# A change to a kernel

A Trainium2 kernel in raw Bass. Each change is traced through the code before it is run; then its result is given, and at the end why.

## The inputs

From the reference program:

~~~python
kernel_name = 'mk_hybrid_d1_jaxref_r8_d9f480'
~~~

The reference program's inputs, by name, type and shape:

~~~text
L0_attn_a_x: float32 [1, 2048, 128]
L0_attn_a_W_Q: float32 [128, 128]
L0_attn_a_W_K: float32 [128, 128]
L0_attn_a_W_V: float32 [128, 128]
L0_attn_a_W_O: float32 [128, 128]
L0_attn_b_w_qkv: float32 [384, 128]
L0_attn_b_w_out: float32 [128, 128]
L0_ffn_W_r: float32 [128, 128]
L0_ffn_W_k: float32 [128, 128]
L0_ffn_W_v: float32 [128, 128]
L0_ffn_mu_r: float32 [128]
L0_ffn_mu_k: float32 [128]
~~~

## The kernel

This version passes the check below. Parts that the changes do not touch are left out, as marked.

~~~python
from contextlib import ExitStack
from collections import namedtuple
from itertools import zip_longest
from math import factorial, floor
import numpy as np
import concourse.bass as bass
from concourse import mybir
F32 = mybir.dt.float32
BF16 = mybir.dt.bfloat16
F32R = mybir.dt.float32r
I32 = mybir.dt.int32
ALU = mybir.AluOpType
ACT = mybir.ActivationFunctionType
AX = mybir.AxisListType
P = 128
T = 2048
D = 128
H = 16
HD = D // H
TILES = T // P
CH = 512
NCH = T // CH
TPC = CH // P
G = H // 4
PAIRS = H // 2
EPS = 1e-5
HALVES = 2
PRODUCTS = HALVES * HALVES
POS_ROWS = 4
CONST_ROWS = POS_ROWS + HALVES
STRIDE, PROD_ROW, SHIFT_ROW = 8, 4, 56
SIDE = 64
BOUND = 30.0
SHIFT = -32.0
UNDERFLOW = 104.0
FAR_GROUPS = 2
LOG2_E, LN2_HIGH, LN2_LOW = 1.4426950408889634, 0.693359375, -2.12194440054690583e-4
TO_INTEGER = 1.5 * 2.0 ** 23
LEAST = -87.0
V1 = HD + 1
WARM_UP = 1
KEEP = 4
W_Q, W_K, W_V, W_O, W_R, W_KK, W_VV, W_QKV, W_OUT, MU_R, MU_K = (
    0, 128, 256, 384, 512, 640, 768, 896, 1280, 1408, 1409)
N_W = 1410
W_FIRST = W_O
C_ID, C_SAME, C_TRI, C_BLK, C_HM, C_CQ, C_SQ, C_CK, C_SK = 0, 128, 256, 384, 512, 528, 656, 784, 912
N_C = 1040
C_FIRST = C_BLK
B_ID, B_TRI = 0, 128
N_B = 256
def program(nc, x_in, w_in, c_in, cb_in, krow_in, qrow_in, out):
    with ExitStack() as ctx:
        def sb(name, shape, dt):
            return ctx.enter_context(nc.sbuf_tensor(name, shape, dt))
        def sem(name):
            return ctx.enter_context(nc.semaphore(name))
        ps = ctx.enter_context(nc.psum_tensor("ps", [P, 8, CH], F32))
        probs = sb("probs", [P, 3 * 4 * CH], F32)
        x = sb("x", [P, TILES, D], F32)
        vaug = sb("vaug", [P, TILES, H * V1], F32)
        ot = sb("ot", [P, CH], F32)
        o_inv = sb("o_inv", [P, 4 * TPC], F32)
        att = sb("att", [P, NCH * CH], F32)
        w = sb("w", [P, N_W], F32)
        cs = sb("cs", [P, N_C], F32)
        cb = sb("cb", [P, N_B], BF16)
        stats = sb("stats", [P, NCH, TPC, 6], F32)
        mv = sb("mv", [P, NCH, TPC, 2], F32)
        veps = sb("veps", [P, NCH, TPC], F32)
        rstd = sb("rstd", [P, NCH, TPC], F32)
        negmean = sb("negmean", [P, NCH, TPC], F32)
        shift_by = sb("shift_by", [P, NCH, TPC], F32)
        neghalf = sb("neghalf", [P, TPC], F32)
        gram = sb("gram", [P, 3, P], F32)
        fourth = sb("fourth", [P, 1], F32)
        largest = sb("largest", [1, 1], F32)
        flag = sb("flag", [1, 1], I32)
        warm = sb("warm", [P, 2], F32)
        far = sb("far", [P, (NCH - 1) * FAR_GROUPS, 4 * TPC, V1], F32)
        summed = sb("summed", [P, 4 * TPC, V1], F32)
        negmax = sb("negmax", [P, H * TILES], F32)
        omu = sb("omu", [P, 2], F32)
        rden = sb("rden", [P, TILES * H], F32)
        parts_last = sb("parts_last", [P, 2, HALVES, CH], F32)
        with ExitStack() as rows:
            def row_tensor(name):
                return rows.enter_context(nc.sbuf_tensor(name, [P, PAIRS, CH], F32R))
            qr = [row_tensor(f"qr{n}") for n in range(NCH)]
            kr = [row_tensor(f"kr{n}") for n in range(NCH - 1)]
            with nc.sbuf_tensor("parts_mid", [P, 2, 2, HALVES, CH], F32) as parts_mid:
                pass
            kr.append(row_tensor(f"kr{NCH - 1}"))
        parts = [[att[:, 0:CH], att[:, 3 * CH:4 * CH]], [att[:, CH:2 * CH], att[:, 2 * CH:3 * CH]]]
        parts = [parts] + [[[z[:, m, i, :] for i in range(HALVES)] for m in range(2)] for z in (parts_mid[:, 0], parts_mid[:, 1], parts_last)]
        scr = sb("scr", [P, 16 * T], F32)
        xt_a = probs[:, 0:T]
        xh_a = probs[:, T:2 * T]
        xt_f = scr[:, 2 * T:3 * T + 1]
        area = [scr[:, T * i:T * (i + 1)] for i in range(2)] + [scr[:, T * i + 8:T * (i + 1) + 8] for i in range(3, 14)]
        (att_t, xh, prev_r, mix_rt, mix_k, relu_k, kact, gate_r, spare, xt_b, q_tmp, qft, prev_k) = area
        k_rot, k_exp, k_relu, k_feat = gate_r, spare, relu_k, kact
        q_rot, q_exp, q_relu, q_feat = prev_r, prev_k, mix_rt, mix_k
        heads_out = mix_k
        k_tmp = att_t
        vb = scr[:, 14 * T + 8:14 * T + 8 + TILES * (D + 1)].rearrange("p (t n) -> p t n", t=TILES)
        kvb = scr[:, 15 * T + CH:15 * T + CH + D + H]
        w_mu = negmax[:, :].rearrange("p (i n) -> p i n", i=2)
        nmt = probs[:, 0:2 * P].rearrange("p (a q) -> p a q", a=2)
        far_x, far_n, far_p, far_probs = (probs[:, 2 * CH * i:2 * CH * (i + 1)].rearrange("p (h q) -> p h q", h=2) for i in range(1, 5))
        far_ot = probs[:, 10 * CH:11 * CH]
        nmp = probs[:, 2 * P:6 * P].rearrange("p (a i q) -> p a i q", a=2, i=HALVES)
        kc = nc.dram_tensor("kc", [NCH, 2, PAIRS, CONST_ROWS, CH], F32, kind="Internal").ap()
        qc = nc.dram_tensor("qc", [NCH, 2, PAIRS, CONST_ROWS, CH], F32, kind="Internal").ap()
        ms = nc.dram_tensor("ms", [2, P, HALVES, P], F32, kind="Internal").ap()
        def sems(names):
            return [sem(s) for s in names.split()]
        x_loaded = [sem(f"x_loaded{n}") for n in range(NCH)]
        x_again = [sem(f"x_again{n}") for n in range(NCH)]
        rows_loaded = [[[sem(f"{m}_rows_loaded{n}_{side}") for side in range(2)] for m in "qk"] for n in range(NCH)]
        const_loaded = [[sem(f"{m}_const_loaded{n}") for m in "qk"] for n in range(NCH)]
        const_copied = [sem(f"const_copied{n}") for n in range(2)]
        first_zeroed, half_zeroed, zeroed = sems("first_zeroed half_zeroed zeroed")
        w_loaded, w_rest, c_loaded, c_rest, cb_loaded, stored = sems("w_loaded w_rest c_loaded c_rest cb_loaded stored")
        ln1_ready = [sem(f"ln1_ready{n}") for n in range(NCH)]
        pool_ready, dve_step = sems("pool_ready dve_step")
        ln_var, ln_rstd, ln_shift, xh_ready, xt_psum, xt_ready = (
            [sem(f"{s}{i}") for i in range(4)] for s in ("ln_var", "ln_rstd", "ln_shift", "xh_ready", "xt_psum", "xt_ready"))
        qk_psum, v_psum, hi_ready, parts_ready, vaug_ready = sems("qk_psum v_psum hi_ready parts_ready vaug_ready")
        v_ready = [sem(f"v_ready{i}") for i in range(2)]
        gram_psum, gram_ready, turns_psum, fourth_ready, bound_psum, flag_ready, branched = sems(
            "gram_psum gram_ready turns_psum fourth_ready bound_psum flag_ready branched")
        g_scores, g_max, g_turned, g_parts, g_stored, g_rows, g_step = sems(
            "g_scores g_max g_turned g_parts g_stored g_rows g_step")
        far_scores, far_exp, far_sums, far_turned, far_kept = sems("far_scores far_exp far_sums far_turned far_kept")
        s_done, exp_done, mask_done, pv_done, ot_ready, o_recip, o_norm = sems(
            "s_done exp_done mask_done pv_done ot_ready o_recip o_norm")
        att_ready, y_psum, y_added = sems("att_ready y_psum y_added")
        mu_ready, shifted, mixed, fk_psum, fr_psum, relu_ready, gate_ready, kact_ready, fv_psum, f_added = sems(
            "mu_ready shifted mixed fk_psum fr_psum relu_ready gate_ready kact_ready fv_psum f_added")
        bq_psum, bk_psum, bv_psum, rot_parts_q, rot_parts_k, bv_ready, rot_ready, rot_last, feat_act, feat_ready, qft_psum, qft_ready, kv_psum, kv_ready = sems(
            "bq_psum bk_psum bv_psum rot_parts_q rot_parts_k bv_ready rot_ready rot_last feat_act feat_ready qft_psum qft_ready kv_psum kv_ready")
        n_psum, n_ready, nt_psum, nt_ready, y2_psum, y2_added = sems("n_psum n_ready nt_psum nt_ready y2_psum y2_added")
        ident = cs[:, C_ID:C_ID + P]
        block = ctx.enter_context(nc.Block())
        def live(c, pair, kb):
            reach = floor((2 * BOUND + UNDERFLOW) * 2.0 ** (pair + 1)) + 1
            return max(0, P * kb - CH * c), min(CH, P * (kb + 1) - 1 + reach - CH * c)
        def pair_blocks(c, pair):
            diagonal = [(TPC * c + j, *live(c, pair, TPC * c + j)) for j in range(TPC)]
            diagonal[0] = (TPC * c, 0, CH)
            full = [(kb, *live(c, pair, kb)) for kb in range(TPC * c) if live(c, pair, kb)[1] > 0]
            if not full:
                return diagonal
            mixed_in = min(TPC - 1, len(full))
            order = [b for pair_of in zip(diagonal, full[:mixed_in]) for b in pair_of]
            return order + diagonal[mixed_in:] + full[mixed_in:]
        def far_blocks(c, pair):
            near = {kb: w1 for kb, _, w1 in pair_blocks(c, pair)}
            return [(kb, near.get(kb, 0)) for kb in range(TPC * (c + 1)) if near.get(kb, 0) < CH]
        Unit = namedtuple("Unit", "c g i lane n last blocks masked step masks")
        ORDER = ((1, 1), (1, 2), (1, 3), (0, 0), (0, 1), (0, 2), (0, 3), (1, 0), (2, 1), (2, 2), (2, 3), (2, 0), (3, 1), (3, 2), (3, 0), (3, 3))
        def units_of(group, lane):
            c, g = group
            both = list(zip_longest(*(pair_blocks(c, 2 * g + u) for u in range(2))))
            return [(c, g, i, lane, i == len(both) - 1, blocks) for i, blocks in enumerate(both)]
        plan = []
        for k, group in enumerate(ORDER):
            units = units_of(group, k % 2)
            for c, g, i, lane, last, blocks in units:
                diagonal = all(b and b[0] >= TPC * c for b in blocks)
                steps_before, masks_before = (plan[-1].step + sum(b is not None for b in plan[-1].blocks),
                                              plan[-1].masks + plan[-1].masked) if plan else (0, 0)
                plan.append(Unit(c, g, i, lane, len(plan), last, blocks, diagonal, steps_before, masks_before))
        ends = [unit for unit in plan if unit.last]
        place = {(unit.c, unit.g): k for k, unit in enumerate(ends)}
        TURN, SCALE = 1, 2
        X_BACK = 8
        DONE_AT, TAKEN_AT = 8, 9
        ASIDE = {9: (0, 0), 10: (0, 1), 12: (0, 2), 13: (1, 0), 14: (1, 1), 15: (1, 2)}
        ASIDES = 3
        assert all(ends[k].i >= TAKEN_AT for k in ASIDE)
        assert all(b.n - a.n >= SCALE for a, b in zip(ends, ends[1:]))
        STEPS = plan[-1].step + sum(b is not None for b in plan[-1].blocks)
        def step_of(unit, u):
            return unit.step + (u if unit.blocks[0] else 0)
        def steps_with(unit):
            return unit.step + sum(b is not None for b in unit.blocks)
        def in_x(unit):
            return unit.n % 4 == 1 and place[unit.c, unit.g] < X_BACK
        def probs_slot(unit):
            i = unit.n
            if in_x(unit):
                return x[:, :, :].rearrange("p t d -> p (t d)").rearrange("p (h q) -> p h q", h=4)
            if i % 4 == 1:
                return parts_last[:, :, :, :].rearrange("p m i q -> p (m i) q")
            k = (0, 0, 1, 2)[i % 4]
            return probs[:, k * 4 * CH:(k + 1) * 4 * CH].rearrange("p (h q) -> p h q", h=4)
        def at_least(eng, s, count):
            if count > 0:
                eng.wait_ge(s, count)
        def cols(n):
            return slice(CH * n, CH * (n + 1))
        def tiles(n):
            return slice(TPC * n, TPC * (n + 1))
        def ln_apply(engine, waits, l, n, dst):
            waits.wait_ge(ln_rstd[l], n + 1)
            for j in range(TPC):
                ins = engine.tensor_scalar(dst[:, P * j:P * (j + 1)], x[:, TPC * n + j, :], negmean[:, n, j:j + 1],
                                           rstd[:, n, j:j + 1], ALU.add, ALU.mult)
            ins.then_inc(xh_ready[l] if l != LN1 else ln1_ready[n], 1)
        def each(*stages):
            for stage in stages:
                for n in range(NCH):
                    stage(n)
        def in_turn(*stages):
            for n in range(NCH + len(stages) - 1):
                for i, stage in enumerate(stages):
                    if stage and 0 <= n - i < NCH:
                        stage(n - i)
        def but_first(stage):
            return lambda n: stage(n) if n else None
        def trail(first, second):
            for n in range(NCH + 1):
                if n < NCH:
                    first(n)
                if n:
                    second(n - 1)
        def low(n):
            return n
        def high(n):
            return 4 + n
        LN1, LN2, LN3, LN4 = range(4)
        ROW_LOADS = 16 * PRODUCTS
        CONST_LOADS = 16 * 2 * 2
        ZEROED = {(1, 1): 1, (0, 0): 2, (2, 1): 3, (2, 0): 4, (3, 0): 5, (3, 1): 6}
        @block.sync
        def _(sp):
            xd = x_in.rearrange("(t p) d -> p t d", p=P)
            def load_x(n):
                sp.dma_start(x[:, tiles(n), :], xd[:, tiles(n), :]).then_inc(x_loaded[n], 16)
            def wait_zeroed(n, m, sides):
                if (n, m) == (0, 1):
                    sp.wait_ge(first_zeroed, 1)
                elif (n, m) == (1, 0):
                    for side in sides:
                        sp.wait_ge(*((first_zeroed, 2), (half_zeroed, 1))[side])
                else:
                    sp.wait_ge(zeroed, ZEROED[n, m])
            def constant_rows(n, m):
                dst, src = ((qr, qc), (kr, kc))[m]
                sp.wait_ge(const_copied[0 if (n, m) in FIRST else 1], 48)
                wait_zeroed(n, m, (0, 1))
                for s in range(2):
                    for a, rows in ((0, slice(0, POS_ROWS)), (SHIFT_ROW, slice(POS_ROWS, CONST_ROWS))):
                        a += SIDE * s
                        sp.dma_start(dst[n][a:a + rows.stop - rows.start, :, :].bitcast(F32),
                                     src[n, s, :, rows].rearrange("j r t -> r j t")).then_inc(const_loaded[n][m], 16)
            def product_rows(n, m, side):
                dst, order = ((qr, (0, 1, 0, 1)), (kr, (0, 0, 1, 1)))[m]
                wait_zeroed(n, m, (side,))
                for i, ready in enumerate((hi_ready, parts_ready)):
                    sp.wait_ge(ready, 2 * n + m + 1)
                    for r in range(PRODUCTS):
                        if order[r] == i:
                            sp.dma_start(dst[n][PROD_ROW + r:P:STRIDE, PAIRS // 2 * side:PAIRS // 2 * (side + 1), :].bitcast(F32),
                                         parts[n][m][i][SIDE * side:SIDE * (side + 1), :]).then_inc(rows_loaded[n][m][side], 16)
            def copy_constants(i, a, b, m):
                dst, src = ((qc, qrow_in), (kc, krow_in))[m]
                sp.dma_start(dst[a:b].rearrange("n s j r t -> (n s j) (r t)"),
                             src[a:b].rearrange("n j t -> (n j) t")).then_inc(const_copied[i], 16)
            FIRST = ((0, 1), (1, 0), (1, 1))
            load_x(0)
            sp.dma_start(w[:, 0:W_FIRST], w_in[:, 0:W_FIRST]).then_inc(w_loaded, 16)
            sp.dma_start(cs[:, 0:C_FIRST], c_in[:, 0:C_FIRST]).then_inc(c_loaded, 16)
            load_x(1)
            for n, m in FIRST:
                copy_constants(0, n, n + 1, m)
            for n in range(2, NCH):
                load_x(n)
            sp.dma_start(cb[:, :], cb_in.bitcast(BF16)).then_inc(cb_loaded, 16)
            for n, m in FIRST:
                constant_rows(n, m)
            for n, m in FIRST:
                product_rows(n, m, 0)
            sp.wait_ge(branched, 1)
            for n, m in FIRST:
                product_rows(n, m, 1)
            copy_constants(1, 0, 1, 0)
            copy_constants(1, 2, NCH, 0)
            copy_constants(1, 2, NCH, 1)
            for n, m in ((0, 0), (2, 0), (2, 1)):
                constant_rows(n, m)
                for side in range(2):
                    product_rows(n, m, side)
            sp.dma_start(cs[:, C_FIRST:N_C], c_in[:, C_FIRST:N_C]).then_inc(c_rest, 16)
            sp.dma_start(w[:, W_FIRST:N_W], w_in[:, W_FIRST:N_W]).then_inc(w_rest, 16)
            for m in range(2):
                constant_rows(NCH - 1, m)
                for side in range(2):
                    product_rows(NCH - 1, m, side)
            sp.wait_ge(flag_ready, 1)
            small = sp.value_load(flag[0:1, 0:1], min_val=0, max_val=1)
            with sp.If(small == 0):
                for n in range(NCH):
                    sp.wait_ge(const_loaded[n][0], CONST_LOADS)
                sp.wait_ge(g_parts, 2)
                sp.dma_start(ms.rearrange("a p i q -> p a (i q)"), nmp.rearrange("p a i q -> p a (i q)")).then_inc(g_stored, 16)
                sp.wait_ge(g_stored, 16)
                for s in range(2):
# ... lines 311 to 327 left out
            def rstd_of(l, n):
                pool.wait_ge(ln_var[l], n + 1)
                nc.gpsimd.tensor_tensor(rstd[:, n], veps[:, n], neghalf[:], ALU.pow).then_inc(ln_rstd[l], 1)
            def shift_of(l, n):
                rstd_of(l, n)
                pool.wait_ge(ln_rstd[l], n + 1)
                nc.gpsimd.tensor_tensor(shift_by[:, n], negmean[:, n], rstd[:, n], ALU.mult).then_inc(ln_shift[l], 1)
            def shift(f, n):
                pool.wait_ge(xt_ready[(LN2, LN4)[f]], n + 1)
                nc.gpsimd.tensor_scalar(prev_r[:, cols(n)], xt_f[:, cols(n)], omu[:, 0:1], 0.0, ALU.mult, ALU.add).then_inc(shifted, 1)
            def turned_qk(n):
                for s, (a, b) in enumerate(((q_rot, q_tmp), (k_rot, k_tmp))):
                    pool.wait_ge((rot_parts_q, rot_parts_k)[s], n + 1)
                    nc.gpsimd.tensor_tensor(a[:, cols(n)], a[:, cols(n)], b[:, cols(n)], ALU.add).then_inc(rot_ready, 1)
# ... lines 342 to 363 left out
        def _(act):
# ... lines 365 to 369 left out
            def turned(psum, ready, n, bank, dst):
                act.wait_ge(psum, n + 1)
                nc.scalar.copy(dst, ps[:, bank, :]).then_inc(ready, 1)
            def take_high(n, s):
                act.wait_ge(qk_psum, 2 * n + s + 1)
                nc.scalar.activation(parts[n][s][0].bitcast(F32R), ps[:, 4 + 2 * s + n % 2, :], ACT.Copy,
                                     scale=(float(HD) ** -0.5, 1.0)[s]).then_inc(hi_ready, 1)
            def take_xt(n):
                turned(xt_psum[LN1], xt_ready[LN1], n, 0, xt_a[:, cols(n)])
            def take_values(n):
                act.wait_ge(v_psum, n + 1)
                act.wait_ge(vaug_ready, 1)
                nc.scalar.copy(vaug[:, tiles(n), 0:H * V1].rearrange("p t (h v) -> p t h v", h=H)[:, :, :, 0:HD],
                               ps[:, 2 + n % 2, :].rearrange("p (t h v) -> p t h v", t=TPC, h=H)).then_inc(v_ready[n % 2], 1)
# ... lines 384 to 394 left out
            def exps(unit):
                slot = probs_slot(unit)
                act.wait_ge(pv_done, unit.n + 1)
                if unit.n == min(other.n for other in plan if other.n % 4 == 1 and not in_x(other)):
                    for m in range(2):
                        for side in range(2):
# ... lines 401 to 410 left out
            def ln_act(l, n):
                act.wait_ge(ln_shift[l], 1 if l == LN2 else n + 1)
                for j in range(TPC):
                    t = TPC * n + j
                    ins = nc.scalar.activation(xh[:, P * t:P * (t + 1)], x[:, t, :], ACT.Identity,
                                               bias=shift_by[:, n, j:j + 1], scale=rstd[:, n, j:j + 1])
                ins.then_inc(xh_ready[l], 1)
            def load_table(f):
                nc.scalar.activation(warm[:, 0:1], neghalf[:, 0:1], f)
            def relu(f, n):
                act.wait_ge(fk_psum, NCH * f + n + 1)
                nc.scalar.activation(relu_k[:, cols(n)], ps[:, high(n), :], ACT.Relu).then_inc(relu_ready, 1)
            def gate(f, n):
                act.wait_ge(fr_psum, NCH * f + n + 1)
                nc.scalar.activation(gate_r[:, cols(n)], ps[:, low(n), :], ACT.Sigmoid).then_inc(gate_ready, 1)
            def take_v(n):
                act.wait_ge(bv_psum, n + 1)
                nc.scalar.copy(vb[:, tiles(n), 0:D], ps[:, high(n), :].rearrange("p (t d) -> p t d", t=TPC)).then_inc(bv_ready, 1)
            def feature_parts(s, n):
                src, e, r = ((q_rot, q_exp, q_relu), (k_rot, k_exp, k_relu))[s]
                act.wait_ge(*((rot_ready, 2 * n + s + 1) if n < NCH - 1 else (rot_last, s + 1)))
                nc.scalar.activation(e[:, cols(n)], src[:, cols(n)], ACT.Exp).then_inc(feat_act, 1)
                nc.scalar.activation(r[:, cols(n)], src[:, cols(n)], ACT.Relu).then_inc(feat_act, 1)
            def turned_f(f, n):
                l = (LN2, LN4)[f]
                turned(xt_psum[l], xt_ready[l], n, low(n), xt_f[:, 1 + CH * n:1 + CH * (n + 1)])
            def turned_b(n):
                turned(xt_psum[LN3], xt_ready[LN3], n, low(n), xt_b[:, cols(n)])
# ... lines 439 to 456 left out
            turned_b(3)
            trail(lambda n: [feature_parts(s, n) for s in range(2)], take_v)
            each(lambda n: turned(qft_psum, qft_ready, n, low(n), qft[:, cols(n)]),
                 lambda n: turned(nt_psum, nt_ready, n, low(n), att_t[:, cols(n)]))
            load_table(ACT.Sigmoid)
            in_turn(lambda n: ln_act(LN4, n), lambda n: turned_f(1, n), lambda n: relu(1, n), lambda n: gate(1, n))
        @block.vector
        def _(dve):
            steps = [0]
            def then(ins):
                steps[0] += 1
                ins.then_inc(dve_step, 1)
                dve.wait_ge(dve_step, steps[0])
            def ln_stats(l, n):
                for j in range(TPC):
                    steps[0] += 1
                    nc.vector.bn_stats(stats[:, n, j, :], x[:, TPC * n + j, :]).then_inc(dve_step, 1)
                for j in range(TPC):
                    dve.wait_ge(dve_step, steps[0] - TPC + 1 + j)
                    ins = nc.vector.bn_aggr(mv[:, n, j, :], stats[:, n, j, :])
                then(ins)
                nc.vector.tensor_scalar(negmean[:, n], mv[:, n, :, 0], -1.0, None, ALU.mult)
                nc.vector.tensor_scalar(veps[:, n], mv[:, n, :, 1], EPS, None, ALU.add).then_inc(ln_var[l], 1)
            def ln1_stats(n):
                dve.wait_ge(x_loaded[n], 16)
                ln_stats(LN1, n)
            def ln1_apply(n):
                if n % 2 == 0:
                    ln_apply(nc.vector, dve, LN1, n, xh_a[:, cols(n)])
            def low_half(n, s):
                dve.wait_ge(hi_ready, 2 * n + s + 1)
                nc.vector.scalar_tensor_tensor(parts[n][s][1], ps[:, 4 + 2 * s + n % 2, :], (float(HD) ** -0.5, 1.0)[s],
                                               parts[n][s][0], ALU.mult, ALU.subtract).then_inc(parts_ready, 1)
            def take_values(n):
                dve.wait_ge(v_psum, n + 1)
                nc.vector.tensor_copy(vaug[:, tiles(n), 0:H * V1].rearrange("p t (h v) -> p t h v", h=H)[:, :, :, 0:HD],
                                      ps[:, 2 + n % 2, :].rearrange("p (t h v) -> p t h v", t=TPC, h=H)).then_inc(v_ready[n % 2], 1)
            def bound(step):
                if step == 0:
                    dve.wait_ge(gram_psum, 1)
                    for i in range(2):
                        ins = nc.vector.tensor_tensor(gram[:, i, :], ps[:, 1, P * i:P * (i + 1)], cs[:, C_SAME:C_SAME + P], ALU.mult)
                    ins.then_inc(gram_ready, 1)
                if step == 1:
                    dve.wait_ge(turns_psum, 1)
                    then(nc.vector.tensor_copy(gram[:, 2, :], ps[:, 1, 0:P]))
                    then(nc.vector.tensor_tensor(gram[:, 2, :], ps[:, 1, P:2 * P], gram[:, 2, :], ALU.mult))
                    nc.vector.tensor_reduce(fourth[:, :], gram[:, 2, :], AX.X, ALU.add).then_inc(fourth_ready, 1)
                if step == 2:
                    dve.wait_ge(bound_psum, 1)
                    then(nc.vector.tensor_reduce(largest[:, :], ps[0:1, 1, 0:P], AX.X, ALU.max))
                    nc.vector.tensor_scalar(flag[0:1, 0:1], largest[:, :], (BOUND * float(HD) ** 0.5 / D) ** 4, None,
                                            ALU.is_le).then_inc(flag_ready, 1)
            nc.vector.memset(vaug[:, :, :].rearrange("p t (h v) -> p t h v", h=H)[:, :, :, HD:V1], 1.0).then_inc(vaug_ready, 1)
            nc.vector.memset(qr[1].bitcast(F32)[:, PAIRS // 2:, :], 0.0).then_inc(half_zeroed, 1)
            ln1_stats(0)
            ln1_apply(0)
            dve.wait_ge(c_loaded, 16)
            ln1_stats(1)
            ln1_stats(2)
            bound(0)
            ln1_stats(3)
            for s in range(2):
                low_half(0, s)
            ln1_apply(2)
            bound(1)
            for n in range(1, NCH):
                low_half(n, 0)
                low_half(n, 1)
                if n == 1:
                    bound(2)
                if n % 2:
                    take_values(n)
            dve.wait_ge(flag_ready, 1)
            small = dve.value_load(flag[0:1, 0:1], min_val=0, max_val=1)
            with dve.If(small == 0):
                nc.vector.memset(rden[:, 0:1], 0.0).then_inc(g_max, 2)
                for qb in range(TILES):
                    for h in range(H):
                        dve.wait_ge(g_scores, H * qb + h + 1)
                        column = P * (h % 2) + 32 * (qb // TPC) + TPC * (h // 2) + qb % TPC
                        nc.vector.tensor_reduce(negmax[:, column:column + 1],
                                                ps[:, 4 * (h % 2):4 * (h % 2) + 4, :].rearrange("p b n -> p (b n)")[:, 0:(qb + 1) * P],
                                                AX.X, ALU.max, negate=True).then_inc(g_max, 1)
                for a in range(2):
                    dve.wait_ge(g_turned, a + 1)
                    nc.vector.tensor_scalar(nmt[:, a, :], ps[:, a, 0:P], SHIFT, None, ALU.add).then_inc(g_step, 1)
                    dve.wait_ge(g_step, 2 * a + 1)
                    nc.vector.tensor_copy(nmp[:, a, 0, :].bitcast(F32R), nmt[:, a, :]).then_inc(g_step, 1)
                    dve.wait_ge(g_step, 2 * a + 2)
                    nc.vector.tensor_tensor(nmp[:, a, 1, :], nmt[:, a, :], nmp[:, a, 0, :], ALU.subtract).then_inc(g_parts, 1)
                dve.wait_ge(pool_ready, 2)
                done, g_steps = [0, 0], [4]
                def go(ins):
                    g_steps[0] += 1
                    ins.then_inc(g_step, 1)
                    dve.wait_ge(g_step, g_steps[0])
                for c in range(1, NCH):
                    for g in range(FAR_GROUPS):
                        nc.vector.memset(far_probs[:, 0, :], 0.0).then_inc(far_exp, 1)
                        for u in range(2):
                            for _, w1 in far_blocks(c, 2 * g + u):
                                done[0] += 1
                                dve.wait_ge(far_scores, done[0])
                                y, n, p, e = (z[:, :, w1:CH] for z in (far_x, far_n, far_p, far_probs))
                                go(nc.vector.tensor_scalar(y, ps[:, 0:2, w1:CH], LEAST, None, ALU.max))
                                go(nc.vector.tensor_scalar(n, y, LOG2_E, TO_INTEGER, ALU.mult, ALU.add))
                                go(nc.vector.tensor_scalar(n, n, -TO_INTEGER, None, ALU.add))
                                go(nc.vector.scalar_tensor_tensor(y, n, -LN2_HIGH, y, ALU.mult, ALU.add))
                                go(nc.vector.scalar_tensor_tensor(y, n, -LN2_LOW, y, ALU.mult, ALU.add))
                                go(nc.vector.tensor_scalar(p, y, 1.0 / factorial(8), None, ALU.mult))
                                for k in range(7, 0, -1):
                                    go(nc.vector.scalar_tensor_tensor(p, p, 1.0 / factorial(k), y, ALU.add, ALU.mult))
                                go(nc.vector.tensor_scalar(n.bitcast(I32), n, 127.0, 2.0 ** 23, ALU.add, ALU.mult))
                                nc.vector.scalar_tensor_tensor(e, p, 1.0, n, ALU.add, ALU.mult).then_inc(far_exp, 1)
                        done[1] += 1
                        dve.wait_ge(far_sums, done[1])
                        nc.vector.transpose(far_ot, ps[:, 6, :]).then_inc(far_turned, 1)
                        dve.wait_ge(far_turned, done[1])
                        nc.vector.tensor_copy(far[:, FAR_GROUPS * (c - 1) + g],
                                              far_ot.rearrange("p (b r) -> p b r", r=32)[:, :, 0:V1]).then_inc(far_kept, 1)
                dve.wait_ge(far_kept, done[1])
            dve.wait_ge(pool_ready, 2)
            def turn_sums(k):
                dve.wait_ge(pv_done, 4 + ends[k].n + 1)
                at_least(dve, o_norm, k)
                nc.vector.transpose(ot[:], ps[:, 6 + ends[k].lane, :]).then_inc(ot_ready, 1)
            def scale(k):
                c, g = ends[k].c, ends[k].g
                for m in range(2):
                    if k == (place[0, 0], 0)[m]:
                        for side in range(2):
                            dve.wait_ge(rows_loaded[0][m][side], ROW_LOADS)
                dve.wait_ge(ot_ready, k + 1)
                sums = ot[:, :].rearrange("p (b r) -> p b r", r=32)
                if c > 0 and g < FAR_GROUPS:
                    then(nc.vector.tensor_tensor(summed[:], sums[:, :, 0:V1], far[:, FAR_GROUPS * (c - 1) + g], ALU.add))
                    sums = summed
                nc.vector.reciprocal(o_inv[:], sums[:, :, HD]).then_inc(o_recip, 1)
                dve.wait_ge(o_recip, k + 1)
                nc.vector.tensor_tensor(att[:, cols(c)].rearrange("p (b r) -> p b r", r=32)[:, :, HD * g:HD * (g + 1)], sums[:, :, 0:HD],
                                        o_inv[:].unsqueeze(2).broadcast_to([P, 4 * TPC, HD]), ALU.mult).then_inc(o_norm, 1)
                if k == max(place[c, i] for i in range(G)):
                    dve.wait_ge(o_norm, k + 1)
                    nc.vector.transpose(att_t[:, cols(c)], att[:, cols(c)]).then_inc(att_ready, 1)
            def add_y(n, bank):
                dve.wait_ge(x_again[n], 16)
                dve.wait_ge(y_psum, n + 1)
                nc.vector.tensor_tensor(x[:, tiles(n), :], ps[:, bank, :].rearrange("p (t d) -> p t d", t=TPC), x[:, tiles(n), :],
                                        ALU.add).then_inc(y_added, 1)
                dve.wait_ge(y_added, n + 1)
                ln_stats(LN2, n)
            def mixes(n, bank):
                dve.wait_ge(xt_psum[LN2], n + 1)
                nc.vector.tensor_copy(xt_f[:, 1 + CH * n:1 + CH * (n + 1)], ps[:, bank, :]).then_inc(xt_ready[LN2], 1)
                dve.wait_ge(xt_ready[LN2], n + 1)
                now, last = xt_f[:, 1 + CH * n:1 + CH * (n + 1)], xt_f[:, cols(n)]
                nc.vector.tensor_scalar(prev_r[:, cols(n)], last, omu[:, 0:1], None, ALU.mult)
                then(nc.vector.tensor_scalar(mix_k[:, cols(n)], last, omu[:, 1:2], None, ALU.mult))
                then(nc.vector.scalar_tensor_tensor(mix_k[:, cols(n)], now, w[:, MU_K:MU_K + 1], mix_k[:, cols(n)], ALU.mult, ALU.add))
                nc.vector.scalar_tensor_tensor(mix_rt[:, cols(n)], now, w[:, MU_R:MU_R + 1], prev_r[:, cols(n)],
                                               ALU.mult, ALU.add).then_inc(mixed, 1)
            def weights_of_mixes():
                dve.wait_ge(c_rest, 16)
                dve.wait_ge(w_rest, 16)
                then(nc.vector.tensor_scalar(omu[:, :], w[:, MU_R:MU_K + 1], -1.0, 1.0, ALU.mult, ALU.add))
                nc.vector.memset(xt_f[:, 0:1], 0.0)
                nc.vector.tensor_scalar(w_mu[:, 0], w[:, W_KK:W_KK + D], w[:, MU_K:MU_K + 1], None, ALU.mult)
                nc.vector.tensor_scalar(w_mu[:, 1], w[:, W_KK:W_KK + D], omu[:, 1:2], None, ALU.mult).then_inc(mu_ready, 1)
            def aside(k):
                turn, n = ASIDE[k]
                bank = 6 + 1 - ends[k].lane
                if turn:
                    mixes(n, bank)
                else:
                    if n == 0:
                        weights_of_mixes()
                    add_y(n, bank)
                    ln_apply(nc.vector, dve, LN2, n, xh[:, cols(n)])
            def follow(unit):
                if unit.masked:
                    w0 = unit.blocks[0][1]
                    slot = probs_slot(unit)[:, :, w0:w0 + P]
                    dve.wait_ge(exp_done, 3 + steps_with(unit))
                    nc.vector.tensor_tensor(slot, slot, cs[:, C_TRI:C_TRI + P].unsqueeze(1).broadcast_to([P, 4, P]),
                                            ALU.min).then_inc(mask_done, 1)
                for k, end in enumerate(ends):
                    if unit.n == end.n + TURN:
                        turn_sums(k)
                    if unit.n == end.n + SCALE:
                        scale(k)
                if place[unit.c, unit.g] in ASIDE and unit.i == TAKEN_AT:
                    aside(place[unit.c, unit.g])
            for unit in plan:
                follow(unit)
            turn_sums(len(ends) - 1)
            scale(len(ends) - 1)
            nc.vector.memset(vb[:, :, D:D + 1], 1.0)
            def mix_r(f, n):
                dve.wait_ge(shifted, f + (n + 1 if f else 1))
                nc.vector.scalar_tensor_tensor(mix_rt[:, cols(n)], xt_f[:, 1 + CH * n:1 + CH * (n + 1)], w[:, MU_R:MU_R + 1],
                                               prev_r[:, cols(n)], ALU.mult, ALU.add).then_inc(mixed, 1)
            def k_squared(f, n):
                dve.wait_ge(relu_ready, NCH * f + n + 1)
                nc.vector.scalar_tensor_tensor(kact[:, cols(n)], ps[:, high(n), :], 0.0, relu_k[:, cols(n)],
                                               ALU.max, ALU.mult).then_inc(kact_ready, 1)
            def add_mix(f, n, l):
                dve.wait_ge(gate_ready, NCH * f + n + 1)
                dve.wait_ge(fv_psum, NCH * f + n + 1)
                then(nc.vector.tensor_tensor(gate_r[:, cols(n)], ps[:, high(n), :], gate_r[:, cols(n)], ALU.mult))
                nc.vector.tensor_tensor(x[:, tiles(n), :], x[:, tiles(n), :], gate_r[:, cols(n)].rearrange("p (t d) -> p t d", t=TPC),
                                        ALU.add).then_inc(f_added, 1)
                if l is not None:
                    dve.wait_ge(f_added, NCH * f + n + 1)
                    ln_stats(l, n)
            def rope(s, n):
                rot, tmp_all, bank, c_cos, c_sin = ((q_rot, q_tmp, high(n), C_CQ, C_SQ), (k_rot, k_tmp, low(n), C_CK, C_SK))[s]
                dve.wait_ge((bq_psum, bk_psum)[s], n + 1)
                a = ps[:, bank, :].rearrange("p (t h e) -> p t h e", t=TPC, h=H)
                cos, sin = (cs[:, c0 + HD * TPC * n:c0 + HD * TPC * (n + 1)].rearrange("p (t e) -> p t e", t=TPC).unsqueeze(2)
                            for c0 in (c_cos, c_sin))
                r, tmp = (z[:, cols(n)].rearrange("p (t h e) -> p t h e", t=TPC, h=H) for z in (rot, tmp_all))
                e = HD // 2
                nc.vector.tensor_tensor(r, a, cos.broadcast_to([P, TPC, H, HD]), ALU.mult)
                nc.vector.tensor_tensor(tmp[:, :, :, 0:e], a[:, :, :, e:], sin[:, :, :, 0:e].broadcast_to([P, TPC, H, e]), ALU.mult)
                nc.vector.tensor_tensor(tmp[:, :, :, e:], a[:, :, :, 0:e], sin[:, :, :, e:].broadcast_to([P, TPC, H, e]),
                                        ALU.mult).then_inc((rot_parts_q, rot_parts_k)[s], 1)
                if n == NCH - 1:
                    dve.wait_ge((rot_parts_q, rot_parts_k)[s], NCH)
                    nc.vector.tensor_tensor(rot[:, cols(n)], rot[:, cols(n)], tmp_all[:, cols(n)], ALU.add).then_inc(rot_last, 1)
            def features(n):
                for s, (e, r, feat) in enumerate(((q_exp, q_relu, q_feat), (k_exp, k_relu, k_feat))):
                    dve.wait_ge(feat_act, 4 * n + 2 * s + 2)
                    nc.vector.scalar_tensor_tensor(feat[:, cols(n)], e[:, cols(n)], 1.0, r[:, cols(n)],
                                                   ALU.min, ALU.add).then_inc(feat_ready, 1)
            for n in range(ASIDES):
                k_squared(0, n)
            add_y(3, high(3))
            for n in range(ASIDES):
                add_mix(0, n, LN3)
            mix_r(0, 3)
            k_squared(0, 3)
            rope(0, 0)
            rope(1, 0)
            add_mix(0, 3, LN3)
            for n in range(1, NCH + 2):
                if n < NCH:
                    rope(0, n)
                    rope(1, n)
                if n >= 2:
                    features(n - 2)
            dve.wait_ge(kv_psum, 1)
            nc.vector.tensor_tensor(kvb[:, 0:D], ps[:, high(0), 0:D], cs[:, C_BLK:C_BLK + D], ALU.mult)
            nc.vector.tensor_scalar(kvb[:, D:D + H], cs[:, C_HM:C_HM + H], ps[:, high(0), D:D + 1], None, ALU.mult).then_inc(kv_ready, 1)
            def divide(n):
                dve.wait_ge(n_psum, n + 1)
                sums = ps[:, 2 * n:2 * n + 2, :].rearrange("p b (u m) -> p (b u) m", u=2)
                inv = rden[:, TPC * H * n:TPC * H * (n + 1)].rearrange("p (t h) -> p t h", h=H)
                then(nc.vector.tensor_scalar(inv, sums[:, :, D:D + H], 1e-6, None, ALU.max))
                then(nc.vector.reciprocal(inv, inv))
                nc.vector.tensor_tensor(heads_out[:, cols(n)].rearrange("p (t h v) -> p t h v", t=TPC, v=HD),
                                        sums[:, :, 0:D].rearrange("p t (h v) -> p t h v", v=HD),
                                        inv.unsqueeze(3).broadcast_to([P, TPC, H, HD]), ALU.mult).then_inc(n_ready, 1)
            def add_y2(n):
                dve.wait_ge(y2_psum, n + 1)
                nc.vector.tensor_tensor(x[:, tiles(n), :], ps[:, high(n), :].rearrange("p (t d) -> p t d", t=TPC), x[:, tiles(n), :],
                                        ALU.add).then_inc(y2_added, 1)
                dve.wait_ge(y2_added, n + 1)
                ln_stats(LN4, n)
            each(divide,
                 add_y2)
            trail(lambda n: (mix_r(1, n), k_squared(1, n)), lambda n: add_mix(1, n, None))
        @block.tensor
        def _(pe):
            def turn(src, bank, done):
                for j in range(TPC):
                    ins = nc.tensor.transpose(ps[:, bank, P * j:P * (j + 1)], src[:, P * j:P * (j + 1)], ident)
                ins.then_inc(done, 1)
            def natural(bank, src, c0):
                for j in range(TPC):
                    ins = nc.tensor.matmul(ps[:, bank, P * j:P * (j + 1)], src[:, P * j:P * (j + 1)], w[:, c0:c0 + D],
                                           start=True, stop=True)
                return ins
            def turn_ln1(n):
                pe.wait_ge(ln1_ready[n], 1)
                at_least(pe, xt_ready[LN1], n)
                turn(xh_a[:, cols(n)], 0, xt_psum[LN1])
            def query_or_key(n, s):
                pe.wait_ge(xt_ready[LN1], n + 1)
                if n >= 2:
                    pe.wait_ge(parts_ready, 2 * (n - 2) + s + 1)
                nc.tensor.matmul(ps[:, 4 + 2 * s + n % 2, :], w[:, (W_Q, W_K)[s]:(W_Q, W_K)[s] + D], xt_a[:, cols(n)],
                                 start=True, stop=True).then_inc(qk_psum, 1)
            def values(n):
                at_least(pe, v_ready[n % 2], n // 2)
                natural(2 + n % 2, xt_a[:, cols(n)], W_V).then_inc(v_psum, 1)
            def gram_products():
                for i, c0 in enumerate((W_Q, W_K)):
                    ins = nc.tensor.matmul(ps[:, 1, P * i:P * (i + 1)], w[:, c0:c0 + D], w[:, c0:c0 + D], start=True, stop=True)
                ins.then_inc(gram_psum, 1)
            def fourth_powers():
                pe.wait_ge(gram_ready, 1)
                for i in range(2):
                    ins = nc.tensor.matmul(ps[:, 1, P * i:P * (i + 1)], gram[:, i, :], gram[:, 1 - i, :], start=True, stop=True)
                ins.then_inc(turns_psum, 1)
            def sum_of_heads():
                pe.wait_ge(fourth_ready, 1)
                nc.tensor.matmul(ps[0:1, 1, 0:P], fourth[:, :], cs[:, C_SAME:C_SAME + P], start=True, stop=True).then_inc(bound_psum, 1)
# ... lines 765 to 770 left out
            def wait_rows(n, m, side):
                if (n, m, side) not in rows_seen:
                    rows_seen.add((n, m, side))
                    pe.wait_ge(const_loaded[n][m], CONST_LOADS)
                    pe.wait_ge(rows_loaded[n][m][side], ROW_LOADS)
            def keep_clock(count, bank):
                for _ in range(count):
                    nc.tensor.matmul(ps[:, bank, 0:2 * P], cb[:, B_ID:B_ID + P], cb[:, 0:2 * P], start=True, stop=True)
            def turn_ahead(n):
                if n + 1 < NCH:
                    turn_ln1(n + 1)
# ... lines 782 to 799 left out
            with pe.If(small == 0):
# ... lines 801 to 809 left out
                for qb in range(TILES):
                    for h in range(H):
                        a, j = SIDE * (h % 2), h // 2
                        pe.wait_ge(g_max, H * qb + h + 1)
                        for k0 in range(0, (qb + 1) * P, CH):
                            k1 = min(k0 + CH, (qb + 1) * P)
                            bank = 4 * (h % 2) + k0 // CH
                            nc.tensor.matmul(ps[:, bank, 0:k1 - k0],
# ... lines 818 to 867 left out
            def weigh(unit):
                if unit.i == 0:
                    ended = [place[e.c, e.g] for e in ends if e.lane == unit.lane and e.n < unit.n]
                    if ended:
                        pe.wait_ge(ot_ready, 1 + max(ended))
                    if place[unit.c, unit.g] - 1 in ASIDE:
                        turn, n = ASIDE[place[unit.c, unit.g] - 1]
                        pe.wait_ge((y_added, xt_ready[LN2])[turn], n + 1)
                pe.wait_ge(exp_done, 3 + steps_with(unit))
# ... lines 877 to 886 left out
            def aside(unit):
                k = place[unit.c, unit.g]
                if k not in ASIDE or unit.i != DONE_AT:
                    return
                turn_it, n = ASIDE[k]
                pe.wait_ge(ot_ready, k)
                pe.wait_ge(*((att_ready, n + 1), (xh_ready[LN2], n + 1))[turn_it])
# ... lines 894 to 914 left out
            def stage(ready, free):
                for s, count in (ready, free):
                    at_least(pe, s, count)
            def project(n):
                stage((att_ready, n + 1), (ot_ready, G * NCH) if n == 3 else (exp_done, 3 + STEPS))
                natural(high(n), att_t[:, cols(n)], W_O).then_inc(y_psum, 1)
            def turn_ln2(n):
                stage((xh_ready[LN2], n + 1), (exp_done, 3 + STEPS))
                turn(xh[:, cols(n)], low(n), xt_psum[LN2])
            def mix_k_in(f, n):
                stage((xt_ready[(LN2, LN4)[f]], n + 1), ((y_added, y2_added)[f], n + 1))
                if f == 0 and n < ASIDES:
                    stage((mixed, n + 1), (exp_done, 3 + STEPS))
                    nc.tensor.matmul(ps[:, high(n), :], w[:, W_KK:W_KK + D], mix_k[:, cols(n)], start=True, stop=True).then_inc(fk_psum, 1)
                    return
                pe.wait_ge(mu_ready, 1)
                for i in range(2):
                    ins = nc.tensor.matmul(ps[:, high(n), :], w_mu[:, i], xt_f[:, CH * n + 1 - i:CH * (n + 1) + 1 - i],
                                           start=(i == 0), stop=(i == 1))
                ins.then_inc(fk_psum, 1)
            def mix_r_in(f, n):
                stage((mixed, NCH * f + n + 1), (xt_ready[(LN2, LN4)[f]], n + 1))
                ins = natural(low(n), mix_rt[:, cols(n)], W_R)
                ins.then_inc(fr_psum, 1)
            def mix_out(f, n):
                stage((kact_ready, NCH * f + n + 1), (kact_ready, NCH * f + n + 1))
                natural(high(n), kact[:, cols(n)], W_VV).then_inc(fv_psum, 1)
            def turn_ln3(n):
                stage((xh_ready[LN3], n + 1), (gate_ready, n + 1))
                turn(xh[:, cols(n)], low(n), xt_psum[LN3])
            def q_b(n):
                stage((xt_ready[LN3], n + 1), (f_added, n + 1))
                natural(high(n), xt_b[:, cols(n)], W_QKV).then_inc(bq_psum, 1)
            def k_b(n):
                stage((xt_ready[LN3], n + 1), (xt_ready[LN3], n + 1))
                natural(low(n), xt_b[:, cols(n)], W_QKV + D).then_inc(bk_psum, 1)
            def v_b(n):
                stage((xt_ready[LN3], n + 1), (rot_parts_q, n + 1))
                natural(high(n), xt_b[:, cols(n)], W_QKV + 2 * D).then_inc(bv_psum, 1)
            def turn_q(n):
                stage((feat_ready, 2 * n + 1), (rot_parts_k, n + 1))
                turn(q_feat[:, cols(n)], low(n), qft_psum)
            def summarize(n):
                stage((feat_ready, 2 * n + 2), (bv_ready, n + 1))
                for j in range(TPC):
                    t = TPC * n + j
                    ins = nc.tensor.matmul(ps[:, high(0), 0:D + 1], k_feat[:, P * t:P * (t + 1)], vb[:, t, :],
                                           start=(t == 0), stop=(t == TILES - 1))
                if n == NCH - 1:
                    ins.then_inc(kv_psum, 1)
            def numerators(n):
                stage((kv_ready, 1), (qft_ready, NCH))
                for j in range(TPC):
                    t = TPC * n + j
                    ins = nc.tensor.matmul(ps[:, t // 2, t % 2 * (CH // 2):t % 2 * (CH // 2) + D + H], qft[:, P * t:P * (t + 1)],
                                           kvb[:, 0:D + H], start=True, stop=True)
                ins.then_inc(n_psum, 1)
            def turn_heads(n):
                stage((n_ready, n + 1), (n_ready, n // 2 + 1))
                turn(heads_out[:, cols(n)], low(n), nt_psum)
            def project_b(n):
                stage((nt_ready, n + 1), (n_ready, high(n) // 2 + 1))
                natural(high(n), att_t[:, cols(n)], W_OUT).then_inc(y2_psum, 1)
            def turn_ln4(n):
                stage((xh_ready[LN4], n + 1), (nt_ready, n + 1))
                turn(xh[:, cols(n)], low(n), xt_psum[LN4])
            def mix_rv(f, n):
                mix_r_in(f, n)
                mix_out(f, n)
            def qk_b(n):
                q_b(n)
                k_b(n)
# ... lines 987 to 1014 left out
    def high(a):
        return (np.ascontiguousarray(a, f).view(np.uint32) & np.uint32(0xFFFFF000)).view(f)
    def bits(a):
        return (np.ascontiguousarray(a, f).view(np.uint32) >> np.uint32(16)).astype(np.uint16)
# ... lines 1019 to 1043 left out
def kernel(L0_attn_a_x, L0_attn_a_W_Q, L0_attn_a_W_K, L0_attn_a_W_V, L0_attn_a_W_O, L0_attn_b_w_qkv, L0_attn_b_w_out,
# ... lines 1045 to 1060 left out
    args = [nc.dram_tensor(name, a.shape, mybir.dt.from_np(a.dtype), kind="ExternalInput").ap() for name, a in arrays.items()]
    out = nc.dram_tensor("out_y", (T, D), F32, kind="ExternalOutput").ap()
# ... lines 1063 to 1066 left out
~~~

## The check

Each version is built for the chip and then run in the instruction-level simulator with its race detector on. The run must end, and the outputs must be finite and agree with the reference within bounds. A version can fail by a data race, a semaphore race, a deadlock, NaN or inf, wrong values, a read of memory that it has not written, or a refusal by the build. The simulator fills memory that was never written with NaN and refuses most reads of bytes that still belong to an earlier tile.

## Change 1, to the kernel above

~~~diff
--- before.py
+++ after.py
@@ -159,7 +159,7 @@
             near = {kb: w1 for kb, _, w1 in pair_blocks(c, pair)}
             return [(kb, near.get(kb, 0)) for kb in range(TPC * (c + 1)) if near.get(kb, 0) < CH]
         Unit = namedtuple("Unit", "c g i lane n last blocks masked step masks")
-        ORDER = ((1, 1), (1, 2), (1, 3), (0, 0), (0, 1), (0, 2), (0, 3), (1, 0), (2, 1), (2, 2), (2, 3), (2, 0), (3, 1), (3, 2), (3, 0), (3, 3))
+        ORDER = ((1, 1), (1, 2), (0, 1), (1, 3), (0, 2), (2, 1), (0, 3), (2, 2), (0, 0), (2, 3), (1, 0), (3, 1), (2, 0), (3, 2), (3, 0), (3, 3))
         def units_of(group, lane):
             c, g = group
             both = list(zip_longest(*(pair_blocks(c, 2 * g + u) for u in range(2))))
@@ -177,7 +177,7 @@
         TURN, SCALE = 1, 2
         X_BACK = 8
         DONE_AT, TAKEN_AT = 8, 9
-        ASIDE = {9: (0, 0), 10: (0, 1), 12: (0, 2), 13: (1, 0), 14: (1, 1), 15: (1, 2)}
+        ASIDE = {9: (0, 0), 11: (0, 1), 12: (1, 0), 13: (0, 2), 14: (1, 1), 15: (1, 2)}
         ASIDES = 3
         assert all(ends[k].i >= TAKEN_AT for k in ASIDE)
         assert all(b.n - a.n >= SCALE for a, b in zip(ends, ends[1:]))
@@ -584,7 +584,7 @@
             def scale(k):
                 c, g = ends[k].c, ends[k].g
                 for m in range(2):
-                    if k == (place[0, 0], 0)[m]:
+                    if k == (min(place[0, i] for i in range(G)), 0)[m]:
                         for side in range(2):
                             dve.wait_ge(rows_loaded[0][m][side], ROW_LOADS)
                 dve.wait_ge(ot_ready, k + 1)
@@ -629,7 +629,7 @@
                 if turn:
                     mixes(n, bank)
                 else:
-                    if n == 0:
+                    if n == 1:
                         weights_of_mixes()
                     add_y(n, bank)
                     ln_apply(nc.vector, dve, LN2, n, xh[:, cols(n)])
~~~

### Trace

1. Hunks in order.
   - `ORDER` interleaves chunks. This moves `Unit.n`, lane, probs slot and `in_x` choices, the sum bank `6 + lane`, and the semaphore counts derived from them.
   - `ASIDE` becomes 9:(0,0), 11:(0,1), 12:(1,0), 13:(0,2), 14:(1,1), 15:(1,2). It touches banks 6/7, `att_ready`, `xh_ready[LN2]`, `y_added` and `xt_ready[LN2]`.
   - `scale` waits for `rows_loaded[0][0]` at the first chunk-0 group. It touches `att` and `parts[0]`.
   - `weights_of_mixes` moves to `n == 1`. It touches `omu`, `w_mu`, `xt_f[:,0]` and `mu_ready`.

2. New places: (1,1)0, (1,2)1, (0,1)2, (1,3)3, (0,2)4, (2,1)5, (0,3)6, (2,2)7, (0,0)8, (2,3)9, (1,0)10, (3,1)11, (2,0)12, (3,2)13, (3,0)14, (3,3)15. All 16 groups appear once. Last places per chunk are 8, 10, 12, 15, so `att_ready` still rises in chunk order 0, 1, 2, 3.

3. Do the asserts hold? Chunk-0 groups have 4 units, so the gap between ends is at least 4 >= `SCALE`. For (2,0), pair 0 has reach 329: a full block is live when 128(kb+1)+328 > 1024, giving kb 5..7, so 3+4 = 7 blocks. Pair 1 has reach 657: kb 2..7, so 10 blocks. The last `i` is 9, exactly `TAKEN_AT`. Group (2,3) has 12 units, and chunk 3 groups have more than 10. The assert passes, with (2,0) at its limit.

4. Are aside inputs ready?
   - k=9: PE waits `att_ready` 1; `scale(8)` runs at group 9, i=1, before DVE's `aside` at i=9.
   - k=11: `att_ready` 2 comes from `scale(10)` at i=1 of group 11.
   - k=13: `att_ready` 3 comes from `scale(12)`.
   - k=12 needs `xh_ready[LN2]` 1, raised in aside 9; k=14 needs 2, from 11; k=15 needs 3, from 13.
   - `pe.wait_ge(ot_ready, k)` is met by `turn_sums(k-1)` at i=0 of group k.

   No cycle appears.

5. Does the tight k=12 case let PE overwrite a bank being read? Group 12 is lane 0, so the aside bank is 7. Group 11's sums there have been transposed (`ot_ready` 12). DVE reads bank 7 in `mixes(0,7)` at i=9. Group 13 is lane 1 and writes bank 7 next; `weigh` at i=0 has `place - 1` = 12 in `ASIDE` and waits `xt_ready[LN2]` 1. That increment is on the copy out of bank 7. For k=11, bank 6 goes to group 12 after `y_added` 2. After k=9, group 10 waits `y_added` 1. At i=9 of (2,0) pair 0 has no block, so `masked` is false and DVE does not block on a mask first. Bank reuse is closed by these waits.

6. `att` against `parts[0]`: `parts[0][0]` uses columns 0 and 3, `parts[0][1]` columns 1 and 2. `scale(0)` writes column 1 after m=1. `scale(2)` is the first write to column 0, and min(place[0, i]) is 2, so both sides of m=0 are awaited there. Chunk 2 (place 5) and chunk 3 (place 11) follow both waits. Keeping `place[0, 0]` = 8 would have left a race; the hunk moves it. Sync loads (0,0) after `branched`, with no printed wait on attention, so no deadlock arises.

7. Moved `weights_of_mixes`: who reads its results before aside 11? `add_y(0)`, `ln_stats` and `ln_apply` use neither `omu` nor `w`. `mixes(0)` at k=12 reads `omu` and `xt_f[:,0]`. `omu` passes through `then`, and the memset is followed by waited steps in `ln_stats(LN2, 1)`. `mu_ready` is awaited only in `mix_k_in` for later work. PE's W_O read at k=9 preceded this DVE call before the change as well; its own wait lies in the omitted part of `aside`.

8. The x slot: units before place 8 number 8+8+4+8+4+12+4+12 = 60, so the last `in_x` unit is n=57, and parts_last starts at n=61. `add_y(0)` runs near n=64+9=73, waiting `x_again[0]`. The reload code is left out, but the need comes after unit 57 can finish. `exps` selects its row waits by a minimum computed from `plan`, so it follows to 61.

9. `ot`: `turn_sums(k)` waits `o_norm` k and `scale(k)` comes one unit later. With 4-unit groups (place 2: i=0 turns group 1, i=1 scales it) nothing overlaps. `weigh` at i=0 waits `ot_ready` of the last same-lane group. Masks use `unit.blocks[0][1]`, a property of the group, not of its order.

10. Chunk-2 keys are now needed at place 5. `wait_rows` is keyed by (n, m, side), not by place. DVE's `take_values(3)` precedes the plan; the `v_ready` waits that cover it, `score` and part of `weigh` are left out and remain the open risk.

11. No printed line yields a fault. The riskiest access is `scale(2)` writing `att[:, cols(0)]`, closed by the moved `rows_loaded[0][0]` wait; next is bank 7 after k=12, closed by `xt_ready[LN2]`. The forecast is a pass, with residual doubt in omitted waits.

Verdict before the run: it passes the check (chance of passing: 82 in 100).

### Result

The version passed the check. It also gave the right result on a Trainium2 chip.

## Why change 1 passed

A near version failed with a data race:

~~~text
RaceCondition: Single-core race (core 0)
READ(qr1) without proper synchronization with prior op WRITE(scr) which is DVE instruction #139, but this READ is only synchronized with DVE instructions through #137.
Prior Instruction I-3584 : DVE Memset wait:S[dve_step]>=26 out=[dt.float32@scr_set+4096:[[32768, 128], [1, 1]]] mode=Const constant=0 
Current Instruction I-6562 :  PE Matmult wait:S[exp_done]>=153 out=[dt.float32@ps_set+2048:[[4096, 128], [1, 512]]] in=[dt.float32r@qr1_set:[[4096, 64], [1, 512]], dt.float32r@kr1_set:[[4096, 64], [1, 128]]] start_tensor_calc=True stop_tensor_calc=True tile_size=(64, 128) tile_position=(0, 0) 
~~~

From that version to this one:

~~~diff
--- before.py
+++ after.py
@@ -630,5 +630,5 @@
                     mixes(n, bank)
                 else:
-                    if n == 0:
+                    if n == 1:
                         weights_of_mixes()
                     add_y(n, bank)
~~~

The rule comes from the code and the message: once score rows are filled, an alias of them may be written only after their last matmul. The `rows` stack closes before `scr` is allocated, and the message pairs `scr` with `qr1`. Each row tensor holds 8 * 512 = 4096 words per partition, so `xt_f = scr[:, 2 * T:3 * T + 1]` begins at word 4096, the first word of `qr[1]`, pair 0. `nc.vector.memset(xt_f[:, 0:1], 0.0)` in `weights_of_mixes` therefore destroys a query word of group (1,0).

The new `ORDER` puts (1,0) at place 10. With `if n == 0:` the memset runs in the aside of place 9, before that group's matmuls. The near run reports this: a DVE Memset at `scr_set+4096`, followed by a PE Matmult reading `qr1_set` at offset 0, synchronized only through DVE #137 while the memset is #139. More waiting alone would not make the early zero right.

With `if n == 1:` the memset runs at place 11, i=9. DVE has already passed `turn_sums(10)`, whose `dve.wait_ge(pv_done, 4 + ends[k].n + 1)` follows the value sums of (1,0), hence its scores. In the kernel before the change (1,0) stood at place 7, ahead of the first aside at 9, so `n == 0` was safe there.

The trace in hindsight. The forecast was right, but the trace did not close the deciding risk. Step 7 reached the moved call and asked "who reads its results before aside 11?"; it never asked which bytes the memset overwrites. No step maps `scr` onto `qr`, so step 11's choice of riskiest access missed it.

Step 3 is false in "chunk 3 groups have more than 10": (3,0) has full blocks kb 6..11 for pair 1, so 6 + 4 = 10 units, last i 9; the assert still holds.

Steps 7, 8 and 10 leaned on left-out lines, those of `aside`, `exps` and `score` among them. The pass settles those doubts for this version. It also covers `mixes(0)` at place 12, which in the last unit of (2,0) writes `mix_rt` (words 8200 to 8711 of `scr`) over `qr[2]` pair 0 and the first 8 words of pair 1, whose tenth block belongs to that unit, another alias left untraced.

To carry over. When a reordering of work groups moves a setup call past them, map every byte the call writes, a one-column memset included, onto aliased buffers and find the last reader of those bytes in the new order.
